# A change to a kernel

A Trainium2 kernel in raw Bass. Each change is traced through the code before it is run; then its result is given, and at the end why.

## The inputs

The reference program's inputs, by name, type and shape:

~~~text
x: float32 [16, 64, 256]
ctx_512: float32 [16, 64, 64]
L0_ffn_w_router: float32 [2, 256]
L0_ffn_w_fc: float32 [2, 1024, 256]
L0_ffn_w_proj: float32 [2, 256, 1024]
L1_xattn_Wq: float32 [256, 256]
L1_xattn_Wkv_expand: float32 [512, 64]
L1_xattn_Wout: float32 [256, 256]
L1_ffn_down_w: float32 [256, 128]
L1_ffn_down_b: float32 [128]
L1_ffn_up_w: float32 [128, 256]
L1_ffn_up_b: float32 [256]
L1_ffn_router_w: float32 [256, 8]
L1_ffn_router_b: float32 [8]
L1_ffn_shared_w1: float32 [128, 128]
L1_ffn_shared_b1: float32 [128]
L1_ffn_shared_w2: float32 [128, 128]
L1_ffn_shared_b2: float32 [128]
L1_ffn_core_w: float32 [256, 256]
L1_ffn_core_b: float32 [256]
L1_ffn_e0_w1: float32 [128, 128]
L1_ffn_e0_b1: float32 [128]
L1_ffn_e0_w2: float32 [128, 128]
L1_ffn_e0_b2: float32 [128]
L1_ffn_e1_w1: float32 [128, 256]
L1_ffn_e1_b1: float32 [256]
L1_ffn_e1_w2: float32 [256, 128]
L1_ffn_e1_b2: float32 [128]
L1_ffn_e2_w1: float32 [128, 384]
L1_ffn_e2_b1: float32 [384]
L1_ffn_e2_w2: float32 [384, 128]
L1_ffn_e2_b2: float32 [128]
L1_ffn_e3_w1: float32 [128, 512]
L1_ffn_e3_b1: float32 [512]
L1_ffn_e3_w2: float32 [512, 128]
L1_ffn_e3_b2: float32 [128]
L1_ffn_e4_w1: float32 [128, 128]
L1_ffn_e4_b1: float32 [128]
L1_ffn_e4_w2: float32 [128, 128]
L1_ffn_e4_b2: float32 [128]
L1_ffn_e5_w1: float32 [128, 256]
L1_ffn_e5_b1: float32 [256]
L1_ffn_e5_w2: float32 [256, 128]
L1_ffn_e5_b2: float32 [128]
L1_ffn_e6_w1: float32 [128, 384]
L1_ffn_e6_b1: float32 [384]
L1_ffn_e6_w2: float32 [384, 128]
L1_ffn_e6_b2: float32 [128]
L1_ffn_e7_w1: float32 [128, 512]
L1_ffn_e7_b1: float32 [512]
L1_ffn_e7_w2: float32 [512, 128]
L1_ffn_e7_b2: float32 [128]
~~~

## The kernel

This version passes the check below. Parts that the changes do not touch are left out, as marked.

~~~python
import concourse.bass as bass
from concourse import mybir
from contextlib import ExitStack
fp32 = mybir.dt.float32
bf16 = mybir.dt.bfloat16
u32 = mybir.dt.uint32
ALU = mybir.AluOpType
ACT = mybir.ActivationFunctionType
AX = mybir.AxisListType
P = 128
B, S, D = 16, 64, 256
TILES = B * S // P
# ... lines 13 to 17 left out
NH1, HD1 = 16, 16
# ... lines 19 to 27 left out
MASKED = -3.0e38
PARTS = 3
SLOTS = 6
# ... lines 31 to 73 left out
BANKS = {"S": 4, "H": 2, "Y": 2}
FILLS = {(part, s): "S" for part, names in (("attn0", "q k s p o n"), ("attn1", "kv k q s p o x w m n a r"),
# ... lines 76 to 91 left out
        for part, costs in COST.items()}
# ... lines 93 to 99 left out
    chains, after = [], {}
# ... lines 101 to 127 left out
        for part, n, first, second in (("ffn0", BLOCKS0, "u", "d"), ("ffn1", NCH1, "c", "w")):
# ... lines 129 to 144 left out
    chains, before = chains_and_orders()
# ... lines 146 to 192 left out
            if gelus and (s[0], s[2]) in EXPS and gelus[0] < GROUPS - 2:
                continue
            choices.append((s, c) + tried(s))
        now = max(free["pe"], min(x[2] for x in choices)) + SLACK
        s, c, _, ready, free = max((x for x in choices if x[2] <= now), key=lambda x: urgency(x[0]))
        plan.append(s)
        finish[s] = ready
        taken[c[0]] += 1
        if FILLS.get((s[0], s[2])):
            rings[FILLS[s[0], s[2]]].append(ready)
        if s[0][0] == "f" and s[2] in "vx":
            head = s if s[2] == "v" else None
    return plan
def mixed_network(nc: bass.Bass, x, ctx_in, ctxT, wr0, wf0, wp0, wq1, wkv1, wo1, down_w, down_b,
                  up_w, bias_rows, router_w, router_rows, core_w, w1, b1, w2, b2, out):
    ctx = ExitStack()
    with ctx:
        def sb(name, shape, dt):
            return ctx.enter_context(nc.sbuf_tensor(name, shape, dt))
        def ps(name, shape, dt):
            return ctx.enter_context(nc.psum_tensor(name, shape, dt))
        def sem(name):
            return ctx.enter_context(nc.semaphore(name))
        X = sb("X", [P, TILES, D], fp32)
        C = sb("C", [P, TILES, CTX], fp32)
        CT = sb("CT", [CTX, B * S], fp32)
        CD = sb("CD", [P, B, CTX], fp32)
        WR0 = sb("WR0", [P, DC, E0], fp32)
        WF0 = sb("WF0", [P, E0, DC, HID0], fp32)
        WP0 = sb("WP0", [P, E0, K0, D], fp32)
        WQ1 = sb("WQ1", [P, DC, D], fp32)
        WKV1 = sb("WKV1", [CTX, 2 * D], fp32)
        WO1 = sb("WO1", [P, DC, D], fp32)
        DW = sb("DW", [P, DC, L], fp32)
        DB = sb("DB", [P, 1], fp32)
        UW = sb("UW", [P, D], fp32)
        BR = sb("BR", [P, 2, D], fp32)
        RW = sb("RW", [P, DC, E1], fp32)
        RR = sb("RR", [P, 2, E1], fp32)
        CW = sb("CW", [P, DC, D], fp32)
        W1 = sb("W1", [P, NCH1, P], fp32)
        B1 = sb("B1", [P, NCH1], fp32)
        W2 = sb("W2", [P, NCH1, L], fp32)
        B2 = sb("B2", [P, E1 + 1], fp32)
        identf = sb("identf", [P, P], fp32)
# ... lines 238 to 244 stand in the diff
        rbias = sb("rbias", [P, E1], fp32)
        GB1 = sb("GB1", [P, NCH1], fp32)
        Y0s = sb("Y0s", [P, E1], fp32)
        Y0n = sb("Y0n", [P, E1], fp32)
        Cb = sb("Cb", [P, 1], fp32)
        stats = sb("stats", [P, 4, 6], fp32)
        mv = sb("mv", [P, 4, 2], fp32)
        vare = sb("vare", [P, 4], fp32)
        rstd = sb("rstd", [P, 4], fp32)
        MN = sb("MN", [P, 4, NH0], fp32)
        rec = sb("rec", [P, 4, NH0], fp32)
        Q = sb("Q", [P, 2, D], fp32)
        QR = sb("QR", [P, 2, D], fp32)
        QS = sb("QS", [P, 2, NH0, 64], bf16)
        KR = sb("KR", [P, 2, CTX], fp32)
        KS = sb("KS", [P, 2, NKV0, 64], bf16)
        QT = sb("QT", [P, 2, NH0 // 2, P], bf16)
        K2 = sb("K2", [P, 2, NKV0, 2, 2, S], bf16)
        PT = sb("PT", [P, 2, NH0 // 2, P], fp32)
        V2 = sb("V2", [P, 2, 2, NKV0, 2, 16], fp32)
        OT = QT[:, :, 0:8, :].bitcast(fp32).rearrange("p t (a b) s -> p t a (b s)", b=2)
        O0 = QR
        XA = sb("XA", [P, 2, D], fp32)
        XAT = sb("XAT", [P, 2, DC, P], fp32)
        R1 = sb("R1", [P, 2, D], fp32)
# ... lines 270 to 280 stand in the diff
        statsf = sb("statsf", [P, 2, 6], fp32)
        mvf = sb("mvf", [P, 2, 2], fp32)
        varef = sb("varef", [P, 2], fp32)
        rstdf = sb("rstdf", [P, 2], fp32)
        XN = sb("XN", [P, 2, D], fp32)
        XT0 = sb("XT0", [P, DC, GT], fp32)
        XT1 = sb("XT1", [P, DC, GT], fp32)
        lg = {part: sb(f"lg_{part}", [P, 2, E1], fp32) for part in ("ffn0", "ffn1")}
        pr = {part: sb(f"pr_{part}", [P, 2, E1], fp32) for part in ("ffn0", "ffn1")}
        lmax = {part: sb(f"lmax_{part}", [P, 2], fp32) for part in ("ffn0", "ffn1")}
        lsum = {part: sb(f"lsum_{part}", [P, 2], fp32) for part in ("ffn0", "ffn1")}
        G0 = sb("G0", [P, 2, E0], fp32)
        HH = sb("HH", [P, 2, 512], fp32)
        R0 = sb("R0", [P, 2, 512], fp32)
        A0 = sb("A0", [P, 2, 2, GT], fp32)
        top = sb("top", [P, 2, 8], fp32)
        topi = sb("topi", [P, 2, 8], u32)
        topf = sb("topf", [P, 2, 8], fp32)
        dlt = sb("dlt", [P, 2], fp32)
        ge = sb("ge", [P, 2], fp32)
        gk = sb("gk", [P, 2, 2], fp32)
        oh = sb("oh", [P, 2, E1], fp32)
        gate = sb("gate", [P, 2, E1], fp32)
        GR = sb("GR", [P, 2, E1], fp32)
        GS = sb("GS", [P, 2, 4, E1], bf16)
        GTT = sb("GTT", [32, GT], bf16)
        GX = sb("GX", [P, DC, GT], fp32)
        GH = sb("GH", [P, GT], fp32)
        A1, YS, YG = A0[:, :, 0, :], HH[:, :, 0:GT], R0[:, :, 0:GT]
        ACC = sb("ACC", [P, GT], fp32)
        bank = {n: [ps(f"{n}{i}", [P, 512], fp32) for i in range(k)] for n, k in BANKS.items()}
        plan = make_plan()
        BY_ACT = {("attn0", s) for s in "qpo"} | {("attn1", s) for s in "xqmpoa"}
        BY_ACT |= {("ffn0", "x"), ("ffn1", "x"), ("ffn1", "g"), ("ffn1", "d"), ("ffn1", "c")}
        READERS = ("act", "dve")
        full = {b: sem(f"{b}_full") for b in BANKS}
        free = {(b, r): sem(f"{b}_free_{r}") for b in BANKS for r in READERS}
        uses, order, reads = {}, {b: [] for b in BANKS}, dict.fromkeys(free, 0)
        for step in plan:
            b = FILLS.get((step[0], step[2]))
            if b:
                shared_expert = step[0] == "ffn1" and step[2] == "y" and step[3] == 0
                r = "act" if (step[0], step[2]) in BY_ACT or shared_expert else "dve"
                reads[b, r] += 1
                uses[step] = b, len(order[b]), free[b, r], reads[b, r]
                order[b].append(step)
        def at(*step):
            b, u, _, _ = uses[step]
            return bank[b][u % BANKS[b]]
        def read_out(eng, *step):
            _, _, done, n = uses[step]
            eng.wait_ge(done, n)
        def claim(eng, *step):
            b, u, _, _ = uses[step]
            if u >= BANKS[b]:
                read_out(eng, *order[b][u - BANKS[b]])
            return at(*step), full[b]
        def filled(eng, *step):
            b, u, done, _ = uses[step]
            eng.wait_ge(full[b], u + 1)
            return at(*step), done
        EXP0 = [x for x in plan if x[0] == "attn0" and x[2] == "e"]
        LN = [x for x in plan if x[2] == "v"]
        TURNS = [x for x in plan if x[0][0] == "f" and x[2] == "x"]
        LOGITS = [x for x in plan if x[0][0] == "f" and x[2] == "r"]
        ROUTES = [x for x in plan if (x[0], x[2]) in (("ffn0", "g"), ("ffn1", "e"))]
        ROUTED = {(x[0], x[1]): i + 1 for i, x in enumerate(ROUTES)}
        def block_used(eng, n):
            g, i = divmod(n, BLOCKS0)
            if i == BLOCKS0 - 1:
                filled(eng, "ffn0", g, "y", 1)
            else:
                eng.wait_ge(a0_used, g * (BLOCKS0 - 1) + i + 1)
        INNER = [k for k, (e, c) in enumerate(WORK) if c < CH1[e] - 1]
        def chunk_used(eng, n):
            g, i = divmod(n, NCH1)
            e, c = WORK[i]
            if i in INNER:
                eng.wait_ge(a1_used, g * len(INNER) + INNER.index(i) + 1)
            else:
                filled(eng, "ffn1", g, "y", EXPERTS.index(e))
        ld_x = [sem(f"ld_x{t}") for t in range(TILES)]
        ld_c = sem("ld_c")
        ld_cd = sem("ld_cd")
        ld_f0 = sem("ld_f0")
        ld_p0 = sem("ld_p0")
        ld_kv = sem("ld_kv")
        ld_qo = sem("ld_qo")
        ld_w1 = sem("ld_w1")
        ld_w2 = sem("ld_w2")
        ld_small = sem("ld_small")
        pool_const = sem("pool_const")
        v2_filled = sem("v2_filled")
        v2_ready = sem("v2_ready")
        var_ready = sem("var_ready")
        rstd_ready = sem("rstd_ready")
        qs_ready = sem("qs_ready")
        ks_ready = sem("ks_ready")
        exp_ready = sem("exp_ready")
        xa_ready = sem("xa_ready")
        kh_ready = sem("kh_ready")
        qs1_ready = sem("qs1_ready")
        ks1_ready = sem("ks1_ready")
        ms1_ready = sem("ms1_ready")
        xn_ready = sem("xn_ready")
        z_ready = sem("z_ready")
        e_ready = sem("e_ready")
        half_ready = sem("half_ready")
        a0_ready = sem("a0_ready")
        a0_used = sem("a0_used")
        a1_used = sem("a1_used")
        dlt_ready = sem("dlt_ready")
        ge_ready = sem("ge_ready")
        gs_ready = sem("gs_ready")
        gx_ready = sem("gx_ready")
        gb1_ready = sem("gb1_ready")
        ys_ready = sem("ys_ready")
        acc_ready = sem("acc_ready")
        stored = sem("stored")
        biased = sem("biased")
        dve_step = sem("dve_step")
        pool_step = sem("pool_step")
        def slot(part, t):
            return 2 * (part == "attn1") + t % 2
        def chain(eng, step):
            done = [0]
            def link(ins):
                done[0] += 1
                ins.then_inc(step, 1)
                eng.wait_ge(step, done[0])
            return link
        def run(handlers):
            for part, n, stage, i in plan:
                f = handlers.get((part, stage))
                if f:
                    f(n, i)
        def flat(ap):
            letters = "abcdefg"[:len(ap.shape) - 1]
            return ap.rearrange(f"p {' '.join(letters)} -> p ({' '.join(letters)})") if len(letters) > 1 else ap
        block = ctx.enter_context(nc.Block())
        SMALL = 9
        @block.sync
        def _(sp):
            def rows(t):
                sp.dma_start(X[:, t, :], x[t * P:(t + 1) * P, :]).then_inc(ld_x[t], 16)
            rows(0)
            sp.dma_start(C[:, :, :], ctx_in.rearrange("(t p) d -> p t d", p=P)).then_inc(ld_c, 16)
            rows(1)
            sp.dma_start(CT[:, :], ctxT).then_inc(ld_kv, 16)
            sp.dma_start(WKV1[:, :], wkv1).then_inc(ld_kv, 16)
            for half in range(2):
                sp.dma_start(CD[half * S:(half + 1) * S, :, :], ctx_in.rearrange("(b s) d -> s b d", s=S)
                             ).then_inc(ld_cd, 16)
            sp.dma_start(W2[:, :, :], w2).then_inc(ld_w2, 16)
            rows(2)
            rows(3)
            sp.dma_start(WR0[:, :, :], wr0).then_inc(ld_f0, 16)
            for e in range(E0):
                sp.dma_start(WF0[:, e, :, :], wf0[:, e, :, :]).then_inc(ld_f0, 16)
                sp.dma_start(WP0[:, e, :, :], wp0[:, e, :, :]).then_inc(ld_p0, 16)
            for t in range(4, TILES):
                rows(t)
            sp.dma_start(WQ1[:, :, :], wq1).then_inc(ld_qo, 16)
            sp.dma_start(WO1[:, :, :], wo1).then_inc(ld_qo, 16)
            sp.dma_start(W1[:, :, :], w1).then_inc(ld_w1, 16)
            for t in range(TILES):
                read_out(sp, "ffn1", t // 2, "o", t % 2)
                sp.dma_start(out[t * P:(t + 1) * P, :], X[:, t, :]).then_inc(stored, 16)
            sp.wait_ge(stored, 16 * TILES)
        @block.scalar
        def _(act):
            for dst, src in ((DW[:, :, :], down_w), (DB[:, :], down_b), (UW[:, :], up_w), (BR[:, :, :], bias_rows),
                             (RW[:, :, :], router_w), (RR[:, :, :], router_rows), (CW[:, :, :], core_w),
                             (B1[:, :], b1), (B2[:, :], b2)):
                act.dma_start(dst, src).then_inc(ld_small, 16)
            def evacuate(part, stage, dst, src):
                def f(n, i):
                    b, done = filled(act, part, n, stage, i)
                    nc.scalar.copy(dst(n, i), src(b, i)).then_inc(done, 1)
                return {(part, stage): f}
            def heads(b, rows, k):
                return b[:, :].bitcast(bf16)[0:rows, 0:k * P].rearrange("p (n c) -> p n c", c=P)
            h = {}
            h |= evacuate("attn0", "q", lambda t, i: QT[:, t % 2, 8 * i:8 * i + 8, :], lambda b, i: heads(b, P, 8))
            h |= evacuate("attn0", "p", lambda t, i: flat(PT[:, t % 2, 4 * i:4 * i + 4, :]), lambda b, i: b[:, :])
# ... lines 466 to 472 stand in the diff
            h |= evacuate("ffn0", "x", lambda g, i: flat(XT0[:, :, :]), lambda b, i: b[:, :])
            h |= evacuate("ffn1", "x", lambda g, i: flat(XT1[:, :, :]), lambda b, i: b[:, :])
            h |= evacuate("ffn1", "g", lambda g, i: GTT[:, :], lambda b, i: b[:, :].bitcast(bf16)[0:32, 0:GT])
            def values0(t):
                if t == 0:
                    act.wait_ge(ld_cd, 32)
                    act.wait_ge(v2_filled, 2)
                if t >= 2:
                    filled(act, "attn0", t - 2, "o", 0)
                for half in range(2):
                    rows = slice(half * S, (half + 1) * S)
                    nc.scalar.copy(V2[rows, t % 2, :, :, half, 0:HD0], CD[rows, 2 * t:2 * t + 2, :].rearrange(
                        "p b (k d) -> p b k d", d=HD0)).then_inc(v2_ready, 1)
            def exps0(t, c):
                read_out(act, "attn0", t, "s", c)
                e = flat(PT[:, t % 2, 4 * c:4 * c + 4, :])
                nc.scalar.activation(e, e, ACT.Exp, scale=HD0 ** -0.5).then_inc(exp_ready, 1)
                if c == 3:
                    values0(t)
            def probs1(t, c):
                b, done = filled(act, "attn1", t, "p", c)
                nc.scalar.activation(flat(PT1[:, t % 2, 8 * c:8 * c + 8, :]), b[:, :], ACT.Exp,
                                     scale=HD1 ** -0.5).then_inc(done, 1)
            def keys1(t, _):
                b, _ = filled(act, "attn1", t, "kv", 0)
                if t >= 2:
                    filled(act, "attn1", t - 2, "o", 1)
                key = b[:, 0:D].rearrange("p (h d) -> p h d", d=HD1)
                nc.scalar.copy(KQS[:, t % 2, :, 0, :], key).then_inc(kh_ready, 1)
                nc.scalar.copy(KQS[:, t % 2, :, 3, :], key).then_inc(kh_ready, 1)
                nc.scalar.copy(KQS[:, t % 2, :, 5, :], key).then_inc(kh_ready, 1)
                nc.scalar.copy(V1[:, t % 2, :, 0:HD1], b[:, D:2 * D].rearrange("p (h d) -> p h d", d=HD1)
                               ).then_inc(kh_ready, 1)
            def exps(which, e):
                def f(g, _):
                    act.wait_ge(z_ready, LOGITS.index((which, g, "r", 0)) + 1)
                    nc.scalar.activation(pr[which][:, :, 0:e], lg[which][:, :, 0:e], ACT.Exp).then_inc(e_ready, 1)
                return f
            def half(g, i):
                n = g * BLOCKS0 + i
                b, _ = filled(act, "ffn0", g, "u", i)
                if n >= 2:
                    read_out(act, "ffn0", (n - 2) // BLOCKS0, "u", (n - 2) % BLOCKS0)
                nc.scalar.activation(HH[:, n % 2, :], b[:, :], ACT.Copy, scale=0.5).then_inc(half_ready, 1)
            def top_exp(g, _):
# ... lines 518 to 522 left out
            def inner(g, _):
# ... lines 524 to 526 left out
                nc.scalar.activation(flat(GX[:, :, :]), flat(XT1[:, :, :]), ACT.Gelu).then_inc(gx_ready, 1)
# ... lines 528 to 555 left out
        def _(pool):
            link = chain(pool, pool_step)
            nc.gpsimd.memset(mhalf[:, :], -0.5)
            nc.gpsimd.memset(flat(KS[:, :, :, :]), 0.0)
            def identity(m):
                link(nc.gpsimd.memset(m[:, :], 0.0))
                return nc.gpsimd.affine_select(out=m[:, :], in_=m[:, :], compare_op=ALU.not_equal, fill=1.0, base=0,
                                               pattern=[[-1, P]], channel_multiplier=1)
            link(identity(identb))
# ... lines 565 to 572 left out
            def keys0(t, _):
                if t == 0:
                    pool.wait_ge(ld_c, 16)
                if t >= 2:
                    filled(pool, "attn0", t - 2, "k", 0)
                key = C[:, t, :].rearrange("p (k d) -> p k d", d=HD0)
                rest = KR[:, t % 2, :].rearrange("p (k d) -> p k d", d=HD0)
                def column(s):
                    return KS[:, t % 2, :, s * HD0:(s + 1) * HD0]
                link(nc.gpsimd.tensor_copy(column(0), key))
                link(nc.gpsimd.tensor_tensor(rest, key, column(0), ALU.subtract))
                nc.gpsimd.tensor_copy(column(3), key)
                nc.gpsimd.tensor_copy(column(5), key)
                link(nc.gpsimd.tensor_copy(column(1), rest))
                nc.gpsimd.tensor_copy(column(4), rest)
                nc.gpsimd.tensor_tensor(column(2), rest, column(1), ALU.subtract).then_inc(ks_ready, 1)
            def keys1(t, _):
                read_out(pool, "attn1", t, "kv", 0)
                rest = R1[:, t % 2, :].rearrange("p (h d) -> p h d", d=HD1)
                link(nc.gpsimd.tensor_scalar(KQS[:, t % 2, :, 1, :], rest, 1.0, 0.0, ALU.mult, ALU.add))
                nc.gpsimd.tensor_scalar(KQS[:, t % 2, :, 4, :], rest, 1.0, 0.0, ALU.mult, ALU.add)
                nc.gpsimd.tensor_tensor(KQS[:, t % 2, :, 2, :], rest, KQS[:, t % 2, :, 1, :], ALU.subtract
                                        ).then_inc(ks1_ready, 1)
            def biases(g, _):
                if g == 0:
                    pool.wait_ge(ld_small, 16 * SMALL)
                    link(nc.gpsimd.tensor_tensor(BR[:, 0, :], BR[:, 0, :], BR[:, 1, :], ALU.add))
                pool.wait_ge(xn_ready, 2 * TURNS.index(("ffn1", g, "x", 0)) + 2)
                for t in (2 * g, 2 * g + 1):
                    nc.gpsimd.tensor_tensor(X[:, t, :], X[:, t, :], BR[:, 0, :], ALU.add).then_inc(biased, 1)
            def square(g, i):
                n = g * BLOCKS0 + i
                read_out(pool, "ffn0", g, "u", i)
                if n >= 2:
                    block_used(pool, n - 2)
                nc.gpsimd.tensor_tensor(flat(A0[:, n % 2, :, :]), R0[:, n % 2, :], R0[:, n % 2, :], ALU.mult
                                        ).then_inc(a0_ready, 1)
            def first(t, i):
                norm("attn0")(t, i)
                keys0(t, i)
                if t != 1:
                    return
                link(nc.gpsimd.memset(flat(V2[:, :, :, :, :, :]), 0.0))
                for half in range(2):
                    ones = nc.gpsimd.memset(V2[half * S:(half + 1) * S, :, :, :, half, HD0:HD0 + 1].rearrange(
                        "p t b k c -> p (t b k) c"), 1.0)
                    ones.then_inc(v2_filled, 1)
                    pool.wait_ge(v2_filled, half + 1)
                link(identity(identf))
                for m in (maskS, maskT, sel):
                    nc.gpsimd.memset(flat(m[tuple(slice(None) for _ in m.shape)]), 0.0)
# ... lines 624 to 632 stand in the diff
                for b in range(2):
                    rows = slice(b * S, (b + 1) * S)
                    link(nc.gpsimd.affine_select(out=maskS[rows, :], in_=maskS[rows, :], compare_op=ALU.is_ge,
                                                 fill=MASKED, base=0, pattern=[[-1, S]], channel_multiplier=1))
                    link(nc.gpsimd.affine_select(out=maskT[rows, :], in_=maskT[rows, :], compare_op=ALU.is_ge,
                                                 fill=MASKED, base=0, pattern=[[1, S]], channel_multiplier=-1))
                nc.gpsimd.iota(iota8[:, :], pattern=[[1, E1]], base=0, channel_multiplier=0,
                               allow_small_or_imprecise_dtypes=True).then_inc(pool_const, 1)
            run({("attn0", "v"): first, ("attn1", "v"): norm("attn1"), ("ffn0", "v"): norm("ffn0"),
                 ("ffn1", "v"): norm("ffn1"), ("attn1", "kv"): keys1, ("ffn1", "d"): biases, ("ffn0", "u"): square})
        @block.vector
        def _(dve):
            link = chain(dve, dve_step)
            def setup():
                nc.vector.memset(V1[:, :, :, HD1 + 1:32], 0.0)
                nc.vector.memset(V1[:, :, :, HD1:HD1 + 1], 1.0)
                link(nc.vector.memset(GS[:, :, 3, :].bitcast(u32), 0))
            def variance(part):
                def f(n, _):
                    one = part[0] == "a"
                    tiles = [n] if one else [2 * n, 2 * n + 1]
                    if part == "attn0":
                        dve.wait_ge(ld_x[n], 16)
                    j = slot(part, n)
                    st = [stats[:, j, :]] if one else [statsf[:, k, :] for k in range(2)]
                    m = [mv[:, j, :]] if one else [mvf[:, k, :] for k in range(2)]
                    for k, t in enumerate(tiles):
                        link(nc.vector.bn_stats(st[k], X[:, t, :]))
                    for k, t in enumerate(tiles):
                        link(nc.vector.bn_aggr(m[k], st[k]))
                    src, dst = (mv[:, j:j + 1, 1], vare[:, j:j + 1]) if one else (mvf[:, :, 1], varef[:, :])
                    nc.vector.tensor_scalar(dst, src, EPS, None, ALU.add).then_inc(var_ready, 1)
                return f
            def normed(part, n, k, t, dst):
                j = slot(part, n)
                m, r = (mv[:, j, 0:1], rstd[:, j:j + 1]) if part[0] == "a" else (mvf[:, k, 0:1], rstdf[:, k:k + 1])
                return nc.vector.tensor_scalar(dst, X[:, t, :], m, r, ALU.subtract, ALU.mult)
            def wait_rstd(part, n):
                dve.wait_ge(rstd_ready, LN.index((part, n, "v", 0)) + 1)
            def queries0(t, _):
                wait_rstd("attn0", t)
                link(normed("attn0", t, 0, t, Q[:, t % 2, :]))
                if t >= 2:
                    filled(dve, "attn0", t - 2, "q", 1)
                q = Q[:, t % 2, :].rearrange("p (h d) -> p h d", d=HD0)
                rest = QR[:, t % 2, :].rearrange("p (h d) -> p h d", d=HD0)
                s = QS[:, t % 2, :, 0:SLOTS * HD0].rearrange("p h (s d) -> p h s d", d=HD0)
                link(nc.vector.tensor_copy(s[:, :, 0:3, :], q.unsqueeze(2).to_broadcast([P, NH0, 3, HD0])))
                link(nc.vector.tensor_tensor(rest, q, s[:, :, 0, :], ALU.subtract))
                link(nc.vector.tensor_copy(s[:, :, 3:5, :], rest.unsqueeze(2).to_broadcast([P, NH0, 2, HD0])))
                nc.vector.tensor_tensor(s[:, :, 5, :], rest, s[:, :, 3, :], ALU.subtract).then_inc(qs_ready, 1)
            def blocks0(t, _):
                b, done = filled(dve, "attn0", t, "k", 0)
                for half in range(2):
                    rows = slice(half * S, (half + 1) * S)
                    ins = nc.vector.tensor_copy(K2[rows, t % 2, :, :, half, :], b[:, :].bitcast(bf16)[rows, :].rearrange(
                        "p (k b t) -> p k b t", k=NKV0, b=2))
# ... lines 690 to 692 left out
            def scores_less_max0(t, c):
# ... lines 694 to 696 left out
                scores = b[:, :].rearrange("p (h t) -> p h t", t=S)
                least = MN[:, slot("attn0", t), 8 * c:8 * c + 8]
                link(nc.vector.tensor_reduce(least, scores, AX.X, ALU.max, negate=True))
                nc.vector.tensor_tensor(flat(PT[:, t % 2, 4 * c:4 * c + 4, :]).rearrange("p (h t) -> p h t", t=S), scores,
                                        least.unsqueeze(2).to_broadcast([P, 8, S]), ALU.add).then_inc(done, 1)
            def largest1(t, c):
                b, done = filled(dve, "attn1", t, "s", c)
                nc.vector.tensor_reduce(MN[:, slot("attn1", t), 8 * c:8 * c + 8],
                                        b[:, :].rearrange("p (h t) -> p h t", t=S), AX.X, ALU.max, negate=True
                                        ).then_inc(done, 1)
            def shifts1(t, _):
                read_out(dve, "attn1", t, "s", 1)
                m, s = MN[:, slot("attn1", t), 0:NH1], MS1[:, t % 2, :, :]
                link(nc.vector.tensor_copy(s[:, 0, :], m))
                nc.vector.tensor_tensor(s[:, 1, :], m, s[:, 0, :], ALU.subtract).then_inc(ms1_ready, 1)
            def result0(t, _):
# ... lines 713 to 715 left out
                link(nc.vector.tensor_tensor(O0[:, t % 2, :].rearrange("p (h d) -> p h d", d=HD0), N[:, :, 0:HD0],
                                             rec[:, slot("attn0", t), :].unsqueeze(2).to_broadcast([P, NH0, HD0]), ALU.mult))
# ... lines 718 to 725 left out
            def keys1(t, _):
# ... lines 727 to 730 left out
                nc.vector.tensor_tensor(R1[:, t % 2, :].rearrange("p (h d) -> p h d", d=HD1),
                                        b[:, 0:D].rearrange("p (h d) -> p h d", d=HD1), KQS[:, t % 2, :, 0, :],
# ... lines 733 to 738 left out
            def queries1(t, _):
                b, done = filled(dve, "attn1", t, "w", 0)
                filled(dve, "attn1", t, "k", 1)
                q = b[:, 0:D].rearrange("p (h d) -> p h d", d=HD1)
                rest = R1[:, t % 2, :].rearrange("p (h d) -> p h d", d=HD1)
                s = KQS[:, t % 2, :, :, :]
                link(nc.vector.tensor_copy(s[:, :, 0:3, :], q.unsqueeze(2).to_broadcast([P, NH1, 3, HD1])))
                nc.vector.tensor_tensor(rest, q, s[:, :, 0, :], ALU.subtract).then_inc(done, 1)
                read_out(dve, "attn1", t, "w", 0)
                link(nc.vector.tensor_copy(s[:, :, 3:5, :], rest.unsqueeze(2).to_broadcast([P, NH1, 2, HD1])))
                nc.vector.tensor_tensor(s[:, :, 5, :], rest, s[:, :, 3, :], ALU.subtract).then_inc(qs1_ready, 1)
            def turned_keys1(t, i):
                b, done = filled(dve, "attn1", t, "k", i)
                nc.vector.tensor_copy(KT1[:, t % 2, 8 * i:8 * i + 8, :],
                                      b[:, :].bitcast(bf16)[0:96, :].rearrange("p (n c) -> p n c", c=P)).then_inc(done, 1)
            def divide1(t, _):
                b, done = filled(dve, "attn1", t, "n", 0)
                N = b[:, :].rearrange("p (h x) -> p h x", x=32)
                link(nc.vector.reciprocal(rec[:, slot("attn1", t), 0:NH1], N[:, :, HD1]))
                nc.vector.tensor_tensor(O1[:, t % 2, :].rearrange("p (h d) -> p h d", d=HD1), N[:, :, 0:HD1],
                                        rec[:, slot("attn1", t), 0:NH1].unsqueeze(2).to_broadcast([P, NH1, HD1]), ALU.mult
# ... lines 760 to 764 left out
            def rows(part):
# ... lines 766 to 773 left out
            def less_max(which, e):
                link(nc.vector.tensor_reduce(lmax[which][:, :], lg[which][:, :, 0:e], AX.X, ALU.max))
                nc.vector.tensor_tensor(lg[which][:, :, 0:e], lg[which][:, :, 0:e], lmax[which][:, :].unsqueeze(2).to_broadcast([P, 2, e]),
                                        ALU.subtract).then_inc(z_ready, 1)
            def softmax(which, g, e):
# ... lines 779 to 781 left out
                link(nc.vector.tensor_tensor(pr[which][:, :, 0:e], pr[which][:, :, 0:e], lsum[which][:, :].unsqueeze(2).to_broadcast([P, 2, e]),
# ... lines 783 to 807 left out
            def logits1(g, _):
# ... lines 809 to 812 left out
                nc.vector.tensor_tensor(lg["ffn1"][:, :, :], b[:, 0:2 * E1].rearrange("p (t e) -> p t e", e=E1),
                                        rbias[:, :].unsqueeze(1).to_broadcast([P, 2, E1]), ALU.add).then_inc(done, 1)
                read_out(dve, "ffn1", g, "r", 0)
                less_max("ffn1", E1)
            def two_largest(g, _):
                softmax("ffn1", g, E1)
                if g == 0:
                    dve.wait_ge(pool_const, 1)
# ... lines 821 to 873 left out
            def first(t, i):
                if t == 0:
                    nc.vector.memset(QS[:, :, :, SLOTS * HD0:64], 0.0)
                    for half in range(2):
                        link(nc.vector.memset(K2[half * S:(half + 1) * S, :, :, :, 1 - half, :], 0.0))
# ... lines 879 to 883 left out
            run({("attn0", "v"): first, ("attn0", "ln"): first_queries, ("attn0", "k"): blocks0,
# ... lines 885 to 888 left out
                 ("ffn0", "v"): variance("ffn0"), ("ffn0", "ln"): rows("ffn0"), ("ffn0", "r"): logits0,
                 ("ffn0", "g"): gates0, ("ffn0", "u"): leaky, ("ffn0", "y"): result_ffn0,
                 ("ffn1", "v"): variance("ffn1"), ("ffn1", "ln"): rows("ffn1"), ("ffn1", "r"): logits1,
# ... lines 892 to 894 left out
        def _(pe):
            def mm(o, a, b, start=True, stop=True, shared=False):
                return nc.tensor.matmul(o, a, b, start=start, stop=stop, skip_group_check=shared)
            def turn_queries0(t, i):
# ... lines 899 to 901 left out
                for p in range(8):
                    pair_ = 8 * i + p
                    ins = nc.tensor.transpose(b[:, :].bitcast(bf16)[:, p * P:(p + 1) * P],
                                              flat(QS[:, t % 2, 2 * pair_:2 * pair_ + 2, :]), identb[:, :])
                ins.then_inc(done, 1)
            def turn_keys0(t, _):
                b, done = claim(pe, "attn0", t, "k", 0)
                pe.wait_ge(ks_ready, t + 1)
                for kv in range(NKV0):
                    for half in range(2):
                        ins = nc.tensor.transpose(b[:, :].bitcast(bf16)[half * S:(half + 1) * S, kv * P:(kv + 1) * P],
                                                  KS[:, t % 2, kv, :], identb[:, :])
                ins.then_inc(done, 1)
            def scores0(t, c):
# ... lines 916 to 919 left out
                for i in range(4):
                    pair_ = 4 * c + i
                    for bt in range(2):
                        ins = mm(b[bt * S:(bt + 1) * S, i * P:(i + 1) * P], QT[:, t % 2, pair_, bt * S:(bt + 1) * S],
                                 flat(K2[:, t % 2, pair_ // 2, bt, :, :]))
                ins.then_inc(done, 1)
            def turn_probs0(t, c):
                b, done = claim(pe, "attn0", t, "p", c)
                pe.wait_ge(exp_ready, EXP0.index(("attn0", t, "e", c)) + 1)
                if t == 0 and c == 0:
                    pe.wait_ge(pool_const, 1)
# ... lines 931 to 933 left out
            def values0(t, _):
# ... lines 935 to 938 left out
                for kh in range(2):
                    for bt in range(2):
                        for k4 in range(4):
                            kv = 4 * kh + k4
                            ins = mm(o[32 * k4:32 * k4 + 32, kh, :, bt, :], flat(V2[:, t % 2, bt, kv, :, :]),
                                     PT[:, t % 2, 2 * kv:2 * kv + 2, bt * S:(bt + 1) * S])
                ins.then_inc(done, 1)
            def turn_back(part, src):
                def f(t, _):
                    b, done = claim(pe, part, t, "n", 0)
                    read_out(pe, part, t, "o", 0 if part == "attn0" else 1)
                    for i in range(4):
                        o = src[:, t % 2, i]
                        o = o if len(o.shape) == 2 else flat(o)
                        ins = nc.tensor.transpose(b[:, i * P:(i + 1) * P], o, identf[:, :])
                    ins.then_inc(done, 1)
                return f
            def turn_two(stage, src, wait):
                def f(t, _):
                    b, done = claim(pe, "attn1", t, stage, 0)
                    wait(t)
                    for dc in range(DC):
                        ins = nc.tensor.transpose(b[:, dc * P:(dc + 1) * P], src[:, t % 2, dc * P:(dc + 1) * P], identf[:, :])
                    ins.then_inc(done, 1)
                return f
            def project(stage, src, w, before):
                def f(t, _):
                    b, done = claim(pe, "attn1", t, stage, 0)
                    read_out(pe, "attn1", t, before, 0)
                    if t == 0:
                        pe.wait_ge(ld_qo, 16 * 2)
                    for dc in range(DC):
                        ins = mm(b[:, 0:D], src[:, t % 2, dc, :], w[:, dc, :], start=(dc == 0), stop=(dc == DC - 1))
                    ins.then_inc(done, 1)
                return f
            def keys_values1(t, _):
                b, done = claim(pe, "attn1", t, "kv", 0)
                if t == 0:
                    pe.wait_ge(ld_kv, 16 * 2)
                mm(b[:, :], CT[:, t * P:(t + 1) * P], WKV1[:, :]).then_inc(done, 1)
            def turn_heads1(stage, src, ready):
                def f(t, i):
                    b, done = claim(pe, "attn1", t, stage, i)
                    if i == 0:
                        pe.wait_ge(ready, t + 1)
                    for h in range(8):
                        ins = nc.tensor.transpose(b[:, :].bitcast(bf16)[0:96, h * P:(h + 1) * P],
                                                  flat(src[:, t % 2, 8 * i + h, :, :]), identb[:, :])
                    ins.then_inc(done, 1)
                return f
            def scores1(t, c):
                b, done = claim(pe, "attn1", t, "s", c)
                read_out(pe, "attn1", t, "k", c)
                read_out(pe, "attn1", t, "q", c)
                mm(b[:, :], identb[:, :], maskS[:, :].unsqueeze(1).to_broadcast([P, 8, S]), stop=False, shared=True)
                for h in range(8):
                    for bt in range(2):
                        rows = slice(bt * S, (bt + 1) * S)
                        ins = mm(b[rows, h * S:(h + 1) * S], QT1[:, t % 2, 8 * c + h, rows], KT1[:, t % 2, 8 * c + h, rows],
                                 start=False, shared=True)
                ins.then_inc(done, 1)
# ... lines 1000 to 1006 stand in the diff
                if c == 0:
                    read_out(pe, "attn1", t, "m", 0)
                mm(b[:, :], identb[:, :], maskT[:, :].unsqueeze(1).to_broadcast([P, 8, S]), stop=False, shared=True)
# ... lines 1010 to 1018 stand in the diff
                if bt == 0:
                    read_out(pe, "attn1", t, "p", 1)
                rows = slice(bt * S, (bt + 1) * S)
                for hq in range(4):
                    for h4 in range(4):
                        h = 4 * hq + h4
                        ins = mm(b[32 * h4:32 * h4 + 32, hq * S:(hq + 1) * S], V1[rows, t % 2, h, :], PT1[rows, t % 2, h, :])
                ins.then_inc(done, 1)
            def turn_rows(part):
                def f(g, _):
                    b, done = claim(pe, part, g, "x", 0)
                    i = TURNS.index((part, g, "x", 0))
                    for k in range(2):
                        pe.wait_ge(xn_ready, 2 * i + k + 1)
                        for dc in range(DC):
                            ins = nc.tensor.transpose(b[:, dc * GT + k * P:dc * GT + (k + 1) * P],
                                                      XN[:, k, dc * P:(dc + 1) * P], identf[:, :])
                    ins.then_inc(done, 1)
                return f
            def route(part, xt, w, e):
                def f(g, _):
                    b, done = claim(pe, part, g, "r", 0)
                    read_out(pe, part, g, "x", 0)
                    if g == 0:
                        pe.wait_ge(*((ld_f0, 16 * 3) if part == "ffn0" else (ld_small, 16 * SMALL)))
                    for k in range(2):
                        for dc in range(DC):
                            ins = mm(b[:, k * e:(k + 1) * e], xt[:, dc, k * P:(k + 1) * P], w[:, dc, :],
                                     start=(dc == 0), stop=(dc == DC - 1))
                    ins.then_inc(done, 1)
                return f
            def up0(g, i):
                b, done = claim(pe, "ffn0", g, "u", i)
                e, c0 = divmod(2 * i, K0)
                for c in range(2):
                    for dc in range(DC):
                        ins = mm(b[:, c * GT:(c + 1) * GT], WF0[:, e, dc, (c0 + c) * P:(c0 + c + 1) * P], XT0[:, dc, :],
                                 start=(dc == 0), stop=(dc == DC - 1))
                ins.then_inc(done, 1)
            def down0(g, i):
                n = g * BLOCKS0 + i
                e, c0 = divmod(2 * i, K0)
                if i == 0:
                    for k in range(2):
                        claim(pe, "ffn0", g, "y", k)
# ... lines 1064 to 1066 left out
                for k in range(2):
                    for c in range(2):
                        ins = mm(at("ffn0", g, "y", k)[:, e * D:(e + 1) * D], A0[:, n % 2, c, k * P:(k + 1) * P],
# ... lines 1070 to 1074 left out
            def turn_gates(g, _):
                b, done = claim(pe, "ffn1", g, "g", 0)
                pe.wait_ge(gs_ready, g + 1)
                for k in range(2):
                    ins = nc.tensor.transpose(b[:, :].bitcast(bf16)[0:32, k * P:(k + 1) * P], flat(GS[:, k, :, :]),
                                              identb[:, :])
                ins.then_inc(done, 1)
            def narrow(g, _):
                b, done = claim(pe, "ffn1", g, "d", 0)
                for dc in range(DC):
                    ins = mm(b[:, 0:GT], DW[:, dc, :], XT1[:, dc, :], start=(dc == 0), stop=(dc == DC - 1))
                ins.then_inc(done, 1)
            def zero_row(g, i):
# ... lines 1088 to 1091 left out
                for e in (2 * i, 2 * i + 1):
                    for c in range(CH1[e]):
                        ch = FIRST1[e] + c
                        ins = mm(b[:, e % 2:e % 2 + 1], W2[:, ch, :], GB1[:, ch:ch + 1], start=(c == 0), stop=(c == CH1[e] - 1))
                ins.then_inc(done, 1)
            def up1(g, i):
# ... lines 1098 to 1103 left out
                mm(b[:, 0:GT], W1[:, FIRST1[e] + c, :], GH[:, :]).then_inc(done, 1)
            def down1(g, i):
# ... lines 1106 to 1108 left out
                if c == 0:
# ... lines 1110 to 1112 left out
                    if e < E1:
                        mm(b[:, GT:2 * GT], selG[:, e, :], GTT[:, :])
                last_c = c == CH1[e] - 1
                ins = mm(at(*y)[:, 0:GT], W2[:, FIRST1[e] + c, :], A1[:, (g * NCH1 + i) % 2, :], start=(c == 0), stop=last_c)
                ins.then_inc(full["Y"] if last_c else a1_used, 1)
            def widen(g, k):
# ... lines 1119 to 1121 left out
                for dc in range(DC):
                    mm(b[:, 0:D], GX[:, dc, k * P:(k + 1) * P], CW[:, dc, :], start=(dc == 0), stop=False)
                if k == 0:
                    pe.wait_ge(acc_ready, g + 1)
                mm(b[:, 0:D], ACC[:, k * P:(k + 1) * P], UW[:, :], start=False).then_inc(done, 1)
# ... lines 1127 to 1142 left out
def kernel(**inputs):
# ... lines 1144 to 1152 left out
    arrays = {
        "x": a["x"].reshape(B * S, D),
        "ctx_in": a["ctx_512"].reshape(B * S, CTX),
        "ctxT": a["ctx_512"].reshape(B * S, CTX).T,
# ... lines 1157 to 1180 left out
    args.append(nc.dram_tensor("out_dram", (B * S, D), fp32, kind="ExternalOutput").ap())
    mixed_network(nc, *args)
    r = run(nc, [feed], core_ids=[0])
    return r.results[0]["out_dram"].reshape(B, S, D)
~~~

## The check

Each version is built for the chip and then run in the instruction-level simulator with its race detector on. The run must end, and the outputs must be finite and agree with the reference within bounds. A version can fail by a data race, a semaphore race, a deadlock, NaN or inf, wrong values, a read of memory that it has not written, or a refusal by the build. The simulator fills memory that was never written with NaN and refuses most reads of bytes that still belong to an earlier tile.

## Change 1, to the kernel above

~~~diff
--- before.py
+++ after.py
@@ -238,7 +238,6 @@
         identb = sb("identb", [P, P], bf16)
         maskS = sb("maskS", [P, S], bf16)
         maskT = sb("maskT", [P, S], bf16)
-        sel = sb("sel", [32, NH1, S], bf16)
         selG = sb("selG", [32, E1, P], bf16)
         iota8 = sb("iota8", [P, E1], fp32)
         mhalf = sb("mhalf", [P, 2], fp32)
@@ -270,11 +269,13 @@
         KQS = sb("KQS", [P, 2, NH1, SLOTS, HD1], bf16)
         V1 = sb("V1", [P, 2, NH1, 32], fp32)
         QT1_OT1 = sb("QT1_OT1", [P, 2, NH1, P], bf16)
-        KT1 = sb("KT1", [SLOTS * HD1, 2, NH1, P], bf16)
+        KT1_sel = sb("KT1", [P, 2, NH1, P], bf16)
         MS1 = sb("MS1", [P, 2, 2, NH1], bf16)
-        MT1 = sb("MT1", [32, 2, P], bf16)
         PT1 = sb("PT1", [P, 2, NH1, S], fp32)
         QT1 = QT1_OT1[0:SLOTS * HD1, :, :, :]
+        KT1 = KT1_sel[0:SLOTS * HD1, :, :, :]
+        MT1 = QT1_OT1[SLOTS * HD1:P, :, :, :]
+        sel = KT1_sel[SLOTS * HD1:P, :, :, :]
         OT1 = QT1_OT1[:, :, 0:8, :].bitcast(fp32).rearrange("p t (a b) s -> p t a b s", b=2)
         O1 = XA
         O1T = R1[:, :, :].rearrange("p t (c r) -> p t c r", r=P)
@@ -466,7 +467,8 @@
             h |= evacuate("attn0", "o", lambda t, i: flat(OT[:, t % 2, :, :]), lambda b, i: b[:, :])
             h |= evacuate("attn1", "x", lambda t, i: flat(XAT[:, t % 2, :, :]), lambda b, i: b[:, 0:D])
             h |= evacuate("attn1", "q", lambda t, i: QT1[:, t % 2, 8 * i:8 * i + 8, :], lambda b, i: heads(b, 96, 8))
-            h |= evacuate("attn1", "m", lambda t, i: MT1[:, t % 2, :], lambda b, i: b[:, :].bitcast(bf16)[0:32, 0:P])
+            h |= evacuate("attn1", "m", lambda t, i: MT1[:, t % 2, :, :],
+                          lambda b, i: b[:, :].bitcast(bf16)[SLOTS * HD1:P, 0:P].unsqueeze(1).to_broadcast([32, NH1, P]))
             h |= evacuate("attn1", "o", lambda t, i: OT1[:, t % 2, :, i, :],
                           lambda b, i: b[:, 0:256].rearrange("p (h s) -> p h s", s=S))
             h |= evacuate("attn1", "a", lambda t, i: flat(O1T[:, t % 2, :, :]), lambda b, i: b[:, 0:D])
@@ -624,9 +626,10 @@
                 link(nc.gpsimd.memset(selG[:, :, :], 0.0))
                 for part in range(PARTS):
                     if part < 2:
-                        link(nc.gpsimd.affine_select(out=sel[:, :, :], in_=sel[:, :, :], compare_op=ALU.not_equal,
-                                                     fill=1.0, base=-NH1 * part, pattern=[[-1, NH1], [0, S]],
-                                                     channel_multiplier=1))
+                        for k in range(2):
+                            link(nc.gpsimd.affine_select(out=sel[:, k, :, :], in_=sel[:, k, :, :], compare_op=ALU.not_equal,
+                                                         fill=1.0, base=-NH1 * part, pattern=[[-1, NH1], [0, P]],
+                                                         channel_multiplier=1))
                     link(nc.gpsimd.affine_select(out=selG[:, :, :], in_=selG[:, :, :], compare_op=ALU.not_equal,
                                                  fill=1.0, base=-E1 * part, pattern=[[-1, E1], [0, P]],
                                                  channel_multiplier=1))
@@ -1000,7 +1003,7 @@
             def turn_shifts1(t, _):
                 b, done = claim(pe, "attn1", t, "m", 0)
                 pe.wait_ge(ms1_ready, t + 1)
-                nc.tensor.transpose(b[:, :].bitcast(bf16)[0:32, 0:P], flat(MS1[:, t % 2, :, :]), identb[:, :]
+                nc.tensor.transpose(b[:, :].bitcast(bf16)[SLOTS * HD1:P, 0:P], flat(MS1[:, t % 2, :, :]), identb[:, :]
                                     ).then_inc(done, 1)
             def probs1(t, c):
                 b, done = claim(pe, "attn1", t, "p", c)
@@ -1010,9 +1013,8 @@
                 for h in range(8):
                     for bt in range(2):
                         rows = slice(bt * S, (bt + 1) * S)
-                        o = b[rows, h * S:(h + 1) * S]
-                        mm(o, sel[:, 8 * c + h, :], MT1[:, t % 2, rows], start=False, shared=True)
-                        ins = mm(o, KT1[:, t % 2, 8 * c + h, rows], QT1[:, t % 2, 8 * c + h, rows], start=False, shared=True)
+                        ins = mm(b[rows, h * S:(h + 1) * S], KT1_sel[:, t % 2, 8 * c + h, rows],
+                                 QT1_OT1[:, t % 2, 8 * c + h, rows], start=False, shared=True)
                 ins.then_inc(done, 1)
             def values1(t, bt):
                 b, done = claim(pe, "attn1", t, "o", bt)
~~~

### Trace

1. The hunks in order.
- Line 238: the tensor `sel` [32, NH1, S] bf16 goes.
- Line 270: `KT1` grows to `KT1_sel` [128, 2, 16, 128] bf16. `KT1` is its partitions 0:96 and `sel` its partitions 96:128. `MT1` becomes partitions 96:128 of `QT1_OT1`, shape [32, 2, 16, 128]. `QT1` (0:96) and `OT1` (all 128 partitions, heads 0:8, as fp32) are unchanged.
- Line 466: the ScalarE "m" copy reads PSUM partitions 96:128 and broadcasts over 16 heads into `MT1[:, t % 2, :, :]`.
- Line 624: the `affine_select` on `sel` runs for k = 0, 1 with pattern `[[-1, NH1], [0, P]]`.
- Line 1000: the transpose of `MS1` writes partitions 96:128 of the "m" bank.
- Line 1010: two matmuls become one with K = 128, `KT1_sel` against `QT1_OT1`. No semaphore line changes in this hunk.

2. Space. Bytes per partition are reserved on all 128 partitions, so `KT1_sel` costs the same 2·16·128·2 = 8192 B as `KT1`. The old `sel` (2048 B) and `MT1` (512 B) are freed, and SBUF use falls by 2560 B.

3. Zeroing `sel`. The line `nc.gpsimd.memset(flat(m[tuple(slice(None) for _ in m.shape)]), 0.0)` now meets an AP of shape [32, 2, 16, 128]. The kernel indexes APs in the same manner elsewhere (`QT1[:, t % 2, ...]`), and the free dimensions are contiguous, so `flat` gives [32, 4096] from partition 96. The first `affine_select` follows `link(nc.gpsimd.memset(selG[:, :, :], 0.0))`. Same partitions mean same Q7 cores 6 and 7, each in order. All 4096 columns of partitions 96:128 are written before `pool_const`.

4. Values in `sel`. Does the channel index start at 0 on a slice from partition 96? The mask code uses `maskS[rows, :]` with `rows = slice(64, 128)` and `base=0` for both b, and a causal mask over 64 columns for b = 1 needs a slice-relative index. With channel r: part 0 fills 1.0 where r − h = 0, and part 1 where r − 16 − h = 0. Row r of `flat(MS1[:, t % 2, :, :])` transposed is (part, head) = divmod(r, 16). So `sel[r, k, h, :]` picks the high and low shift of head h, for both k.

5. The merged product. For t = 0, c = 1, h = 7, bt = 1: lhsT `KT1_sel[:, 0, 15, 64:128]` is [128, 64], rhs `QT1_OT1[:, 0, 15, 64:128]` is [128, 64], output `b[64:128, 448:512]`. Rows 0:96 give the old key·query term. Rows 96:128 give sel[r, 0, 15, key] · MT1[r, 0, 15, query] = shift rows 15 and 31 at token 64 + query, equal to the removed matmul. The removed `mm` carried no wait and no increment, and `ins.then_inc(done, 1)` still sits on the last matmul. The order against Pool is the wait on `pool_const` in `turn_probs0` at t = 0, c = 0, earlier on TensorE. `turned_keys1` writes only `KT1`, partitions 0:96, so `sel` stays intact.

6. Operand legality. The transpose has K = 128, input [128, 32] bf16, output [32, 128] bf16 at partition 96. The Trainium skill, "TensorE: Matmul & The Clock Gate", allows a column tile position of 0, 32, 64 or 96 taken from the output's start partition. The run is even and word-aligned. The ScalarE copy reads PSUM 96:128 with a zero step on the head dimension and writes SBUF 96:128; dim 0 steps one row on both sides, 2048 elements per partition. Legal as printed.

7. New overlap: `MT1[:, t % 2]` shares bytes with `OT1[:, t % 2]` on partitions 96:128, heads 0:8. Does the "o" copy of tile t overwrite the shifts before `probs1` reads them? The copy waits `filled(act, "attn1", t, "o", i)`. `values1` at bt = 0 has `read_out(pe, "attn1", t, "p", 1)`, which ScalarE signals after the `probs1` matmuls for c = 1 completed, and c = 0 before them. Closed by that `read_out`.

8. Both writers of those bytes are on ScalarE. m(t) is ordered before o(t) through `read_out(pe, "attn1", t, "m", 0)`, then p, then o. After o(t), heads 0:8 hold outputs; m(t+2) rewrites all 16 heads before `probs1(t+2)` reads, so no stale output enters the product.

9. The other direction: does m(t) overwrite `OT1[:, t % 2]` while `turn_back` of t − 2 still reads it? That reader is the n(t−2) transposes of `src[:, t % 2, i]`, all 128 partitions. The m(t) copy waits on `full["S"]`, incremented by the m(t) transpose. TensorE completes matmuls in program order, by the page cited in step 6, so the question is whether n(t−2) precedes m(t) in the plan. The q(t) copy writes `QT1[:, t % 2, 0:8, :]` over the same `OT1` bytes on partitions 0:96 with only `filled(act, "attn1", t, "q", 0)`, so n(t−2) must be issued on TensorE before q(t). The chain of printed waits continues: `scores1` has `read_out(pe, "attn1", t, "q", c)`, `shifts1` has `read_out(dve, "attn1", t, "s", 1)`, `turn_shifts1` waits `ms1_ready` ≥ t + 1. So m(t) is later than q(t) on every schedule, and whatever orders n(t−2) before the q(t) copy also orders it before the m(t) copy. The plan lines themselves are left out.

10. Trips. t = 0, 1: slots 0 and 1 have no earlier reader, and partitions 96:128 get all 16 heads from m before p. t = 2: slot 0, after n(0) by step 9, and after `probs1(0)`, which precedes o(0) and n(0). t = 7: slot 1, `ms1_ready` ≥ 8, after n(5). TILES = 16·64/128 = 8, so 7 is last.

11. PSUM bits. The mask matmul opens the "p" bank with start set over all 128 partitions and 512 columns, and each merged matmul adds with `start=False`. The "m" bank is read only where the transpose wrote, partitions 96:128, bf16 columns 0:128. The counts in `uses` and `reads` are untouched, so no wait target on `full` or `free` moves.

12. Weighing. No printed line leaves a new access unordered or unwritten, and the arithmetic matches the two removed terms. The riskiest new access is the m(t) copy into bytes that `OT1` held for tile t − 2. It is closed by `pe.wait_ge(ms1_ready, t + 1)`, which places it behind q(t) and so behind n(t−2). The remaining risk is a builder refusal of the bf16 transpose into partition 96 or of the sliced `sel`. The version is expected to pass.

Verdict before the run: it passes the check (chance of passing: 80 in 100).

### Result

The version failed with a data race.

~~~text
RaceCondition: Serialization hazard (Pool instruction with Q7 core 6 writing SBUF partitions 96-111 then Pool instruction with Q7 core 0 writing SBUF partitions 96-111): the earlier instruction is Pool instruction #32 and engine Pool is only synchronized with Pool instructions through #30 when the current instruction issues; two Q7 cores both reading, or both writing, the same 16 SBUF partitions at the same time can corrupt data and hang the Pool engine (seen on trn2 hardware). Make the Pool engine wait for the earlier instruction's completion before it issues the current one.
Earlier instruction:
I-1052 :  PL Memset out=[dt.bfloat16@maskT_set:[[64, 128], [1, 64]]] mode=Const constant=0 
Current instruction:
I-1053 :  PL Memset out=[dt.bfloat16@KT1_set+393216:[[4096, 32], [1, 4096]]] mode=Const constant=0 
~~~

## Trying a fix

The message names two back-to-back memsets in the loop over `maskS`, `maskT` and `sel`: Pool #32 clears all of `maskT`, so its core 6 writes partitions 96-111. The next clears `sel` at `KT1_set+393216`; 393216 / 4096 = 96. Pool cores are counted from the operand's start partition, so core 0 writes 96-111 there, not core 6 as step 3 assumed. `link(identity(identf))` ends at #30, `maskS` is #31, and none of the loop's memsets is linked. The line `sel = KT1_sel[SLOTS * HD1:P, :, :, :]` set it off by moving `sel` from partition 0. A completion wait must separate the two memsets. Linking the loop's memset supplies it without moving `sel`, whose rows must meet `MT1`. The later `affine_select` calls and the `selG` memset are already linked.

~~~diff
--- before.py
+++ after.py
@@ -623,5 +623,5 @@
                 link(identity(identf))
                 for m in (maskS, maskT, sel):
-                    nc.gpsimd.memset(flat(m[tuple(slice(None) for _ in m.shape)]), 0.0)
+                    link(nc.gpsimd.memset(flat(m[tuple(slice(None) for _ in m.shape)]), 0.0))
                 link(nc.gpsimd.memset(selG[:, :, :], 0.0))
                 for part in range(PARTS):
~~~

Pool now waits for `maskT` before it issues the `sel` memset, and for `sel` before `selG`. The three added increments are counted by the same `link`, each wait follows its own increment, and no buffer or other semaphore changes, so no deadlock or space cost arises. The remaining risk is a fault that this early stop hid, chiefly the reuse of `OT1` bytes by the "m" copy or the transpose into partition 96. Both look sound from the printed waits. Chance of passing: 87 in 100.

The patched version passed the check.

The run confirms that the patch cures the fault, by the wait after the `maskT` memset, which stands between the two memsets that the message names, and that no second fault shows in the check; the patched version was not run on a chip. The waits after the `maskS` and `sel` memsets add order beyond the need; nothing of the change is lost. "Both look sound from the printed waits" overstates the `OT1` case: n(t−2) before q(t) rests on left-out plan lines.

## Why change 1 failed

The deciding rule comes from the message: when two Q7 cores both write, or both read, the same 16 partitions in different Pool instructions, a completion wait or an explicit drain must stand between the instructions, even when the tensors differ. The Trainium skill, "GPSIMD Engine Reference", warns that consecutive Pool instructions are no barrier between cores.

Before the change `sel` started at partition 0, as `maskS` and `maskT` do, so the two cores that cleared `sel` wrote the same partitions in all three memsets, each in its own order, and no other core wrote those partitions. The message reports corruption and hangs seen on trn2. This kernel on a chip is not run.

The trace in hindsight. Step 3 visited the line and closed it with "Same partitions mean same Q7 cores 6 and 7, each in order." It assumed that cores follow the absolute partition, and it tested only the memset against the later `affine_select`, never against the `maskT` memset before it.

The printed code showed the pattern. The Pool writes on partition slices, `V2[half * S:(half + 1) * S, ...]` and `maskS[rows, :]`, `maskT[rows, :]`, each follow a wait and are followed by one (`pool.wait_ge(v2_filled, half + 1)` or `link`). The moved `sel` memset had neither directly beside it.

Step 12's "No printed line leaves a new access unordered" falls with step 3. The refusal feared in step 12 did not occur, and the patched version keeps the transpose into partition 96 and the sliced `sel`.

To carry over. When a change moves the operand of a GpSimd compute instruction to another start partition, check the Pool instructions before and after it, including unchanged lines on other tensors. Where different cores, counted from each operand's start partition, both write or both read the same 16 partitions, or one reads bytes that the other writes, a completion wait or an explicit drain must stand between the instructions.
